# A change to a kernel

A Trainium2 kernel in raw Bass. Each change is traced through the code before it is run; then its result is given, and at the end why.

## The inputs

From the reference program:

~~~python
kernel_name = 'mk_seq_preln_d1_jaxref_r4_4c0f5b'
~~~

The reference program's inputs, by name, type and shape:

~~~text
L0_attn_x: float32 [2, 4096, 256]
L0_attn_Wq: float32 [256, 256]
L0_attn_Wk: float32 [256, 256]
L0_attn_Wv: float32 [256, 256]
L0_attn_Wo: float32 [256, 256]
L0_attn_Wf1: float32 [256, 16]
L0_attn_Wf2: float32 [16, 256]
L0_attn_Wg1: float32 [256, 16]
L0_attn_Wg2: float32 [16, 256]
L0_attn_norm_weight: float32 [256]
L0_ffn_w_q: float32 [256, 2048]
L0_ffn_bn_gamma: float32 [2048]
L0_ffn_bn_beta: float32 [2048]
L0_ffn_keys: float32 [8, 64, 2, 128]
L0_ffn_down_embed: float32 [4096, 256]
L0_ffn_up_embed: float32 [4096, 256]
~~~

## The kernel

This version passes the check below. Parts that the changes do not touch are left out, as marked.

~~~python
import concourse.bass as bass
from concourse import mybir
from contextlib import ExitStack
BATCH, SEQ, E = 2, 4096, 256
HEADS, D = 16, 16
P = 128
TOKENS = BATCH * SEQ
EG = E // P
TILE = 512
SUB = TILE // P
STEPS = SEQ // TILE
LN_EPS = 1e-5
FH, KD, TOPK, KEYS = 8, 128, 8, 64
QG = 2 * FH
QC = QG * KD
SIMS = QG * KEYS
EHI, ELO = 128, 32
CAND = 20
PAIRS = P // 2
NQ = 4
CP = PAIRS // NQ
DUP = 16
AG = P // 16
ROUTE = EHI + 2 * ELO + PAIRS + 2 + CAND
XSCALE = 1024.0
PSCALE = 16384.0
GSCALE = 2.0 ** -24
SIM_STEPS = 14
ROUNDER = 1.5 * 2.0 ** 23
SMALLEST = 2.0 ** -100
SUBTILES = TOKENS // P
# ... lines 32 to 35 left out
ALU = mybir.AluOpType
ACT = mybir.ActivationFunctionType
AX = mybir.AxisListType
PP_STEPS = 13
QUAD = 32
UNITS = EG * D
NS = 8
NPROD = 8
LAG = 6
def inner(ap, n):
    if len(ap.shape) == 2:
        return ap.rearrange("p (a o) -> p a o", o=1).broadcast_to([ap.shape[0], ap.shape[1], n])
    return ap.rearrange("p a (b o) -> p a b o", o=1).broadcast_to([*ap.shape, n])
def pairs(eng, dst, a, b):
    eng.tensor_tensor(dst[:, :, 0:8], inner(a[:, :, 0], 8), b[:, :, 0:8], ALU.add)
    eng.tensor_tensor(dst[:, :, 8:12], inner(a[:, :, 1], 4), b[:, :, 0:4], ALU.add)
    for r in (2, 3):
        eng.tensor_tensor(dst[:, :, 8 + 2 * r:10 + 2 * r], inner(a[:, :, r], 2), b[:, :, 0:2], ALU.add)
    eng.tensor_tensor(dst[:, :, 16:20], a[:, :, 4:8], inner(b[:, :, 0], 4), ALU.add)
def attention(nc, x, wq, wk, wv, wo, wf1, wf2, wg1, wg2, norm_w, c_ident, c_sel, c_red, c_bm, down, x1_dram, x2t_dram,
# ... lines 56 to 59 left out
    with ExitStack() as ctx:
        def sb(name, shape, dt=f32):
            return ctx.enter_context(nc.sbuf_tensor(name, shape, dt))
        def ps(name, shape):
            return ctx.enter_context(nc.psum_tensor(name, shape, f32))
        def sem(name):
            return ctx.enter_context(nc.semaphore(name))
# ... lines 67 to 171 left out
        CARRIES = UNITS // 4
        STACKED = 12 * 16
        WLOADS = 13
        def none_before(n):
            return isinstance(n, int) and n == 0
        def passes(eng, body):
            body(0, True, False)
            with nc.Fori(1, STEPS - 1, engines=bass.OrderedEngineSet([eng.engine]), hint_back_edge=True) as it:
                body(it, False, False)
            body(STEPS - 1, False, True)
# ... lines 182 to 195 left out
            def load_in(n, it, b):
                if not none_before(n):
                    sp.wait_ge(s_xn, n)
                sp.dma_start(x_in[:], x_v[b, :, bass.ds(it * SUB, SUB), :]).then_inc(s_xin, 16)
            def load_res(n, it, b):
                if not none_before(n):
                    sp.wait_ge(s_x1, n)
                sp.dma_start(x_res[:], x_v[b, :, bass.ds(it * SUB, SUB), :]).then_inc(s_xres, 16)
            def store(n, it, b):
                sp.wait_ge(s_x2t, n + 1)
                sp.dma_start(x2t_v[:, bass.ds(it * SUB + b * (SEQ // P), SUB), :, :], x2t[:]).then_inc(s_x2st, 16)
                sp.dma_start(x1_v[b, :, bass.ts(it, SUB), :], x1[:]).then_inc(s_x1st, 16)
# ... lines 208 to 239 left out
        def _(pool):
# ... lines 241 to 250 left out
            def head_rstd(n):
                pool.wait_ge(s_var, n + 1)
                nc.gpsimd.tensor_tensor(rstd[:], veps[:], mhalf[:], ALU.pow)
                pool.drain()
                nc.gpsimd.tensor_tensor(mr[:], mv[:, :, 0], rstd[:], ALU.mult)
                pool.drain()
                nc.gpsimd.tensor_tensor(nmr[:], zero[:], mr[:], ALU.subtract).then_inc(s_rstd, 1)
            def tail_rstd(n):
                pool.wait_ge(s_var2, n + 1)
                nc.gpsimd.tensor_tensor(rstd2[:], veps2[:], mhalf[:], ALU.pow)
                pool.drain()
                nc.gpsimd.tensor_tensor(mr2[:], mv2[:, :, 0], rstd2[:], ALU.mult)
                pool.drain()
                nc.gpsimd.tensor_tensor(nmr2[:], zero[:], mr2[:], ALU.subtract).then_inc(s_rstd2, 1)
            def rest(n, g):
                pool.wait_ge(s_ppfree, n * PP_STEPS + 3 + g)
                nc.gpsimd.tensor_tensor(v_r[:, g, :], v_f[:, g, :], v_p[:, 0, g, :], ALU.subtract).then_inc(s_vr, 1)
            def third_part(n, g):
                pool.wait_ge(s_v2, n * EG + g + 1)
                i = nc.gpsimd.tensor_tensor(v_p[:, 2, g, :], v_r[:, g, :], v_p[:, 1, g, :], ALU.subtract)
                if g == EG - 1:
                    i.then_inc(s_vsplit, 1)
            def heavy(n, b, tail, head):
                for u in range(UNITS):
                    pool.wait_ge(s_scan, n * UNITS + u + 1)
                    if u >= NPROD or not none_before(n):
                        pool.wait_ge(s_red, n * UNITS + u - NPROD + 1)
                    nc.gpsimd.tensor_tensor(prod[:, u % NPROD, :], state[:, u % NS, :], q_s[b][:, u // D, :],
# ... lines 279 to 292 left out
            def body(it, first, last):
                heavy(it * 2, 0, not first, True)
                heavy(it * 2 + 1, 1, True, not last)
# ... lines 296 to 298 left out
        def _(act):
            def evac(n, b, step, out, func, scale=1.0):
                act.wait_ge(s_ppfull, n * PP_STEPS + step + 1)
                nc.scalar.activation(out, pp[(b * PP_STEPS + step) % 2][0:out.shape[0], :], func,
                                     scale=scale).then_inc(s_ppfree, 1)
# ... lines 304 to 311 left out
            def tail_norm(n):
# ... lines 313 to 318 left out
                i.then_inc(s_x2, 1)
            def turned(n, b):
                for c in range(EG):
                    evac(n, b, c, xt[:, 0, c, :], ACT.Copy, XSCALE)
# ... lines 323 to 332 left out
            def second_part(n):
                for g in range(EG):
                    act.wait_ge(s_vr, n * EG + g + 1)
                    nc.scalar.activation(v_p[:, 1, g, :], v_r[:, g, :], ACT.Copy).then_inc(s_v2, 1)
            def query(n, b, g):
                evac(n, b, 5 + g, q_s[b][:, g, :], ACT.Silu, w_scl[:, 6:7])
            def keys(n, b, g):
                evac(n, b, 7 + g, k_s[b][:, g, :], ACT.Silu, w_scl[:, 7:8])
            def gates(n, b):
                for g in range(EG):
                    evac(n, b, 9 + g, f_s[b][:, g, :], ACT.Sigmoid)
                for g in range(EG):
                    evac(n, b, 11 + g, g_s[b][:, g, :], ACT.Sigmoid)
            def forget(n, b, g):
                if not (none_before(n) and g == 0):
                    act.wait_ge(s_scan, n * UNITS + g * D)
                nc.scalar.activation(fb[:], f_s[b][:, g, :], ACT.Copy).then_inc(s_fb, 1)
            def tail_sq(n, g):
                act.wait_ge(s_og, n * EG + g + 1)
                ts = slice(g * TILE, (g + 1) * TILE)
                nc.scalar.activation(sq[:, ts], og[:, ts], ACT.Square).then_inc(s_sq, 1)
            def tail_rms(n):
                act.wait_ge(s_ms, n + 1)
                nc.scalar.activation(sq[:], pm[:].rearrange("p c t -> p (c t)"), ACT.Ln, bias=eps[:, 0:1]).then_inc(s_lns, 1)
                act.wait_ge(s_lns, n + 1)
                nc.scalar.activation(sq[:], sq[:], ACT.Exp, scale=-0.5).then_inc(s_rms, 1)
# ... lines 359 to 366 left out
            def during(n, b, tail, head):
# ... lines 368 to 371 left out
                if head:
                    turned(n + 1, 1 - b)
                if tail:
                    tail_rms(n - 1)
# ... lines 376 to 396 left out
            for k, w in enumerate(w_all):
                nc.scalar.activation(w_parts[k][:, 0], w[:], ACT.Copy, scale=w_scl[:, k:k + 1]).then_inc(s_wh, 1)
            turned(0, 0)
            values(0, 0)
            query(0, 0, 0)
# ... lines 402 to 407 left out
            def body(it, first, last):
                n = it * 2
                during(n, 0, not first, True)
                during(n + 1, 1, True, not last)
# ... lines 412 to 417 left out
        def _(dve):
# ... lines 419 to 450 left out
            def head_stats(n, half):
                if half == 0:
                    dve.wait_ge(s_xin, n * 16 + 16)
                for s in (2 * half, 2 * half + 1):
                    nc.vector.bn_stats(st[:, s, :], x_in[:, s, :])
            def head_var(n):
                dve.drain()
                for s in range(SUB):
                    nc.vector.bn_aggr(mv[:, s, :], st[:, s, :])
                dve.drain()
                nc.vector.tensor_scalar(veps[:], mv[:, :, 1], LN_EPS, None, ALU.add).then_inc(s_var, 1)
            def head_low(n, b, c):
                dve.wait_ge(s_ppfree, n * PP_STEPS + c + 1)
                nc.vector.scalar_tensor_tensor(xt[:, 1, c, :], pp[(b * PP_STEPS + c) % 2][:], XSCALE, xt[:, 0, c, :],
                                               ALU.mult, ALU.subtract).then_inc(s_xl, 1)
            def tail_gate(n, b, g):
                dve.wait_ge(s_red, n * UNITS + (g + 1) * D)
                dve.wait_ge(s_ppfree, n * PP_STEPS + PP_STEPS)
                nc.vector.tensor_tensor(og[:, g * TILE:(g + 1) * TILE], o_ps[:], g_s[b][:, g, :],
                                        ALU.mult).then_inc(s_og, 1)
            def tail_ogn(n, g):
                if g == 0:
                    dve.wait_ge(s_rms, n + 1)
                ts = slice(g * TILE, (g + 1) * TILE)
                nc.vector.tensor_tensor(og[:, ts], og[:, ts], sq[:, ts], ALU.mult).then_inc(s_ogn, 1)
# ... lines 476 to 486 left out
            def tail_stats(n, half):
                dve.drain()
                for s in (2 * half, 2 * half + 1):
                    nc.vector.bn_stats(st2[:, s, :], x1[:, s, :])
            def tail_var(n):
                dve.drain()
                for s in range(SUB):
                    nc.vector.bn_aggr(mv2[:, s, :], st2[:, s, :])
                dve.drain()
                nc.vector.tensor_scalar(veps2[:], mv2[:, :, 1], LN_EPS, None, ALU.add).then_inc(s_var2, 1)
            def tail_low(n, c):
                if c == 0:
                    dve.wait_ge(s_x2h, n + 1)
                i = nc.vector.scalar_tensor_tensor(x2t[:, :, EG + c, :], pm[:, c, :].rearrange("p (s t) -> p s t", t=P), XSCALE,
                                                   x2t[:, :, c, :], ALU.mult, ALU.subtract)
                if c == EG - 1:
                    i.then_inc(s_x2t, 1)
            def tail_cacc(n):
                dve.wait_ge(s_cov, n + 1)
                for c in range(EG):
                    i = nc.vector.tensor_tensor(cacc[:, c, c * P:], pm[:, c, c * P:E + 1], cacc[:, c, c * P:], ALU.add)
                i.then_inc(s_cacc, 1)
            def kv_mult(n, b, u):
                dve.wait_ge(s_vb, n * UNITS + u + 1)
                if u >= 2 or not none_before(n):
                    dve.wait_ge(s_scan, n * UNITS + u - 1)
                nc.vector.tensor_tensor(kv[:, u % 2, :], vb[u % 2][:], k_s[b][:, u // D, :], ALU.mult).then_inc(s_kv, 1)
            def scan(n, b, u):
                dve.wait_ge(s_kv, n * UNITS + u + 1)
                if u % D == 0:
                    dve.wait_ge(s_fb, n * EG + u // D + 1)
                if u >= NS or not none_before(n):
                    dve.wait_ge(s_prod, n * UNITS + u - NS + 1)
                    dve.wait_ge(s_carry, n * CARRIES + (u - NS) // 4 + 1)
                nc.vector.tensor_tensor_scan(state[:, u % NS, :], fb[:], kv[:, u % 2, :],
                                             carry[b][:, u:u + 1], ALU.mult, ALU.add).then_inc(s_scan, 1)
            def save_carry(n, b, j):
                dve.wait_ge(s_scan, n * UNITS + 4 * j + 4)
                u = 4 * j
                nc.vector.tensor_copy(carry[b][:, u:u + 4], state[:, u % NS:u % NS + 4, TILE - 1]).then_inc(s_carry, 1)
# ... lines 527 to 558 left out
            def both(piece, *args):
                piece(*args, 0)
                piece(*args, 1)
# ... lines 562 to 566 left out
            def body(it, first, last):
                heavy(it * 2, 0, not first, True, not first, not last)
                heavy(it * 2 + 1, 1, True, not last, not first, not last)
# ... lines 570 to 580 left out
        def _(pe):
# ... lines 582 to 588 left out
            def pp_bank(n, b, step):
                if step >= 2 or not none_before(n):
                    pe.wait_ge(s_ppfree, n * PP_STEPS + step - 1)
                return pp[(b * PP_STEPS + step) % 2]
# ... lines 593 to 619 left out
            def tail_ms(n, g):
                pe.wait_ge(s_sq, n * EG + g + 1)
                if g == 0 and not none_before(n):
                    pe.wait_ge(s_cacc, n)
                i = nc.tensor.matmul(pm[:, g, :], bm[:], sq[:, g * TILE:(g + 1) * TILE], start=True, stop=True)
                if g == EG - 1:
                    i.then_inc(s_ms, 1)
# ... lines 627 to 635 left out
            def tail_x2t(n, c):
                if c == 0:
                    pe.wait_ge(s_x2, n + 1)
                for s in range(SUB):
                    i = nc.tensor.transpose(pm[:, c, s * P:(s + 1) * P], x2[:, s, c * P:(c + 1) * P], ident[:])
                i.then_inc(s_x2tp, 1)
# ... lines 642 to 649 left out
            def spread(n, b, u):
                if u >= 2 or not none_before(n):
                    pe.wait_ge(s_kv, n * UNITS + u - 1)
                nc.tensor.matmul(vb[u % 2][:], sel[:, u % 4, :], v_s[b][:, u % D // 4, u // D, :], start=True,
                                 stop=True).then_inc(s_vb, 1)
            def reduce(n, u):
                pe.wait_ge(s_prod, n * UNITS + u + 1)
                if u % D == 0 and not (none_before(n) and u == 0):
                    pe.wait_ge(s_og, n * EG + u // D)
                nc.tensor.matmul(o_ps[:], red[:, u % D, :], prod[:, u % NPROD, :],
                                 start=u % D == 0, stop=u % D == D - 1).then_inc(s_red, 1)
# ... lines 661 to 692 left out
            def body(it, first, last):
                heavy(it * 2, 0, not first, True, not first)
                heavy(it * 2 + 1, 1, True, not last, not first)
# ... lines 696 to 711 left out
def fold(nc, fw_q, gamma, beta, keys, up, c_route, cacc, stage, res):
    m_w, m_c, ones3, ident, down_t, up_s, iota, iotav, iotac, fold_f, sides, scl = res
    with ExitStack() as ctx:
        def sb(name, shape, dt=f32):
            return ctx.enter_context(nc.sbuf_tensor(name, shape, dt))
        def ps(name, shape):
            return ctx.enter_context(nc.psum_tensor(name, shape, f32))
        def sem(name):
            return ctx.enter_context(nc.semaphore(name))
# ... lines 721 to 766 left out
        s_ds = sem("f_ds")
        s_uh = sem("f_uh")
        s_us = sem("f_us")
        s_mh = sem("f_mh")
        s_ms = sem("f_ms")
        block = ctx.enter_context(nc.Block())
        LOADS = 5
        NKEYT = QG // 8
        NWT = QG // 2
        NDT = EG * ELO // 4
        BY_ACT = NKEYT + NWT
        NUP = 4
        @block.sync
        def _(sp):
            sp.dma_start(fq[:], fw_q.rearrange("(c p) n -> p c n", p=P)).then_inc(s_ld, 16)
            sp.dma_start(kn[:], keys.rearrange("h k p d -> k h p d")).then_inc(s_ld, 16)
            sp.dma_start(gam[:], gamma.rearrange("(g p) -> p g", p=P), allow_slow_non_contiguous=True).then_inc(s_ld, 16)
            sp.dma_start(bet[:], beta.rearrange("(g p) -> p g", p=P), allow_slow_non_contiguous=True).then_inc(s_ld, 16)
            sp.dma_start(route[:], c_route).then_inc(s_ld, 16)
            sp.wait_ge(s_de, NDT)
            sp.dma_start(stage[:], up.rearrange("(p l) c -> p l c", l=ELO)).then_inc(s_up, 16)
        @block.gpsimd
        def _(pool):
            nc.gpsimd.memset(mh[:], -0.5).then_inc(s_pw, 1)
            pool.wait_ge(s_pw, 1)
            pool.wait_ge(s_v, 3)
            nc.gpsimd.tensor_tensor(s_bn[:], var[:], mh[:], ALU.pow).then_inc(s_pw, 1)
        @block.scalar
        def _(act):
# ... lines 796 to 814 left out
            for j in range(NUP):
# ... lines 816 to 818 left out
                ls = slice(j * ELO // NUP, (j + 1) * ELO // NUP)
                nc.scalar.activation(up_s[:, 0, ls], stage[:, ls], ACT.Copy, scale=scl[:, 4:5]).then_inc(s_uh, 1)
        @block.tensor
        def _(pe):
            step = [0]
            def take(i):
                i.then_inc(s_pe, 1)
                step[0] += 1
            def free():
                if 2 <= step[0] < BY_ACT + 2:
                    pe.wait_ge(s_ea, step[0] - 1)
                elif step[0] >= 2:
                    pe.wait_ge(s_ev, step[0] - 1 - BY_ACT)
                return bank[step[0] % 2]
            def largest(k):
                pe.wait_ge(s_mx, k + 1)
                nc.tensor.transpose(ps_mx[0:1, 0:P], mx[:, 2:3], ident[:]).then_inc(s_mt, 1)
                pe.wait_ge(s_sc, k + 1)
                nc.tensor.matmul(ps_mx[:, 256:258], onesr[:], mx1[:, 2:4], start=True, stop=True).then_inc(s_bc, 1)
# ... lines 838 to 907 left out
        def _(dve):
            step = [BY_ACT]
            def full():
                dve.wait_ge(s_pe, step[0] + 1)
                step[0] += 1
                return bank[(step[0] - 1) % 2]
            def magnitude(matrix):
                nc.vector.tensor_reduce(mx[:, 2:3], matrix, AX.X, ALU.max, apply_absolute_value=True).then_inc(s_mx, 1)
# ... lines 916 to 941 left out
            for j in range(NDT):
                dve.wait_ge(s_dh, j + 1)
                c, l4 = j % EG, j // EG
                nc.vector.scalar_tensor_tensor(down_t[:, 1, c, l4 * 4:l4 * 4 + 4, :].rearrange("p a b -> p (a b)"),
                                               bank[2 + j % 2][:], scl[:, 0:1],
                                               down_t[:, 0, c, l4 * 4:l4 * 4 + 4, :].rearrange("p a b -> p (a b)"),
                                               ALU.mult, ALU.subtract).then_inc(s_dl, 1)
            nc.vector.tensor_copy(cacc[:, 1, 0:P], full()[:, 0:P]).then_inc(s_ev, 1)
            nc.vector.tensor_copy(mrow[0:1, :], full()[0:1, 0:E]).then_inc(s_ev, 1)
            dve.drain()
            b = full()
            nc.vector.scalar_tensor_tensor(cc[:], cacc[:, :, 0:E], 1.0 / TOKENS,
                                           b[:, 0:EG * E].rearrange("p (c e) -> p c e", e=E),
                                           ALU.mult, ALU.subtract).then_inc(s_ev, 1)
            dve.drain().then_inc(s_v, 1)
            for j in range(NWT):
                if j == 0:
                    dve.wait_ge(s_ea, BY_ACT)
                nc.vector.tensor_tensor(yw[:, j % 2].rearrange("p a b -> p (a b)"), full()[:],
                                        wt[:, j * 2:j * 2 + 2, :].rearrange("p a b -> p (a b)"), ALU.mult).then_inc(s_ev, 1)
                dve.drain()
                nc.vector.tensor_reduce(var[:, j * 2:j * 2 + 2], yw[:, j % 2], AX.X, ALU.add)
            dve.drain()
            nc.vector.tensor_scalar(var[:], var[:], 0.0, LN_EPS, ALU.max, ALU.add).then_inc(s_v, 1)
            nc.vector.tensor_copy(mean[:], full()[:, 0:QG]).then_inc(s_ev, 1)
            dve.wait_ge(s_pw, 2)
            nc.vector.tensor_tensor(s_bn[:], s_bn[:], gam[:], ALU.mult)
            dve.drain()
            nc.vector.tensor_tensor(mean[:], mean[:], s_bn[:], ALU.mult)
            nc.vector.tensor_tensor(kts[:], kt[:], inner(s_bn[:], KEYS), ALU.mult)
            dve.drain()
            nc.vector.tensor_tensor(cst[:], bet[:], mean[:], ALU.subtract)
            dve.drain()
            nc.vector.tensor_copy(cst3[:], inner(cst[:], 3))
            dve.drain().then_inc(s_v, 1)
            dve.wait_ge(s_up, 16)
            magnitude(stage[:].rearrange("p a b -> p (a b)"))
            scale(2, 1).then_inc(s_us, 1)
            dve.wait_ge(s_mf, 4)
            magnitude(mf[:].rearrange("p a b -> p (a b)"))
            for half in range(2):
                dve.wait_ge(s_mm, 4 + half + 1)
                nc.vector.tensor_copy(cf[:, half * 512:(half + 1) * 512], bank[half][0:3, :])
            scale(1, 2).then_inc(s_ms, 1)
            dve.drain()
            nc.vector.tensor_scalar(cf[:], cf[:], scl[0:3, 2:3], XSCALE, ALU.mult, ALU.mult)
            dve.drain()
            nc.vector.tensor_copy(c1[:], cf[:])
            dve.drain()
            nc.vector.tensor_tensor(cr[:], cf[:], c1[:], ALU.subtract)
            dve.drain()
            nc.vector.tensor_copy(c2[:], cr[:])
            dve.drain()
            nc.vector.tensor_tensor(c3[:], cr[:], c2[:], ALU.subtract)
            nc.vector.tensor_scalar(m_c[:], c1[:], ident[0:3, 0:1], None, ALU.mult)
            dve.drain()
            nc.vector.scalar_tensor_tensor(m_c[:], c2[:], ident[0:3, 1:2], m_c[:], ALU.mult, ALU.add)
            dve.drain()
            nc.vector.scalar_tensor_tensor(m_c[:], c3[:], ident[0:3, 2:3], m_c[:], ALU.mult, ALU.add)
            for j in range(NUP):
                if j == 1:
                    dve.wait_ge(s_mh, 1)
                    nc.vector.scalar_tensor_tensor(m_w[:, 1], mf[:], scl[:, 2:3], m_w[:, 0], ALU.mult, ALU.subtract)
                dve.wait_ge(s_uh, j + 1)
                ls = slice(j * ELO // NUP, (j + 1) * ELO // NUP)
                nc.vector.scalar_tensor_tensor(up_s[:, 1, ls], stage[:, ls], scl[:, 4:5], up_s[:, 0, ls],
                                               ALU.mult, ALU.subtract)
            nc.vector.tensor_scalar(scl[:, 6:7], scl[:, 1:2], 1.0 / XSCALE, None, ALU.mult)
            nc.vector.tensor_scalar(scl[:, 7:8], scl[:, 3:4], 1.0 / XSCALE, None, ALU.mult)
            nc.vector.tensor_scalar(scl[:, 8:9], scl[:, 0:1], GSCALE, None, ALU.mult)
            nc.vector.scalar_tensor_tensor(scl[:, 9:10], scl[:, 1:2], 1.0 / (GSCALE * PSCALE), scl[:, 5:6], ALU.mult, ALU.mult)
def experts(nc, x1_dram, x2t_dram, out, stage, res):
    m_w, m_c, ones3, ident, down_t, up_s, iota, iotav, iotac, fold_f, sides, scl = res
    x1_v = x1_dram.rearrange("(m p) e -> p m e", p=P)
    x2t_v = x2t_dram.rearrange("m p k t -> p m k t")
    with ExitStack() as ctx:
        def sb(name, shape, dt=f32):
            return ctx.enter_context(nc.sbuf_tensor(name, shape, dt))
        def ps(name, shape):
            return ctx.enter_context(nc.psum_tensor(name, shape, f32))
        def sem(name):
            return ctx.enter_context(nc.semaphore(name))
        xs = [sb(f"exs{i}", [P, 2, EG, P], f16) for i in range(2)]
        xt = [sb(f"ext{i}", [P, 2, EG, P], f16) for i in range(2)]
        x1 = [sb(f"ex1{i}", [P, E]) for i in range(2)]
        y = [sb(f"ey{i}", [P, E]) for i in range(2)]
        held = sb("held", [P, 1])
        held_p = sb("held_p", [P, 1])
        held_q = sb("held_q", [P, 1])
        s8 = sb("s8", [P, QG, TOPK])
        i8 = sb("i8", [P, QG, TOPK], u32)
        ix = sb("ix", [P, FH, TOPK])
        iy = sb("iy", [P, FH, TOPK])
        cand = sb("cand", [P, FH, CAND])
        code = sb("code", [P, FH, CAND])
        top = sb("top", [P, FH, TOPK])
        pos = sb("pos", [P, FH, TOPK], u32)
        posh = sb("posh", [P, FH, TOPK], f16)
        oh = sb("oh", [P, FH, TOPK, CAND], f16)
        ohc = sb("ohc", [P, FH, TOPK, CAND])
        ex = sb("ex", [P, FH, TOPK])
        rs = sb("rs", [P, FH])
        pf = sb("pf", [P, FH, TOPK])
        ecode = sb("ecode", [P, FH * TOPK])
        eh = sb("eh", [P, FH * TOPK])
        el = sb("el", [P, FH * TOPK])
        rt = sb("rt", [P, 4, FH * TOPK], f16)
        rtp = sb("rtp", [P, 4, 2, FH * TOPK], f16)
        rtt = [sb(f"rtt{c}", [P, 4, CP, DUP], f16) for c in range(NQ)]
        uh = [sb(f"uh{c}", [P, CP, EHI], f16) for c in range(NQ)]
        vl = [sb(f"vl{c}", [P, 2, CP, 2 * ELO], f16) for c in range(NQ)]
        gp = [sb(f"gp{i}", [P, 2, ELO, P], f16) for i in range(2)]
        gh = [stage[:].rearrange("p (i l) (b t) -> p i (l b) t", i=2, t=P)[:, i].rearrange(
            "p (k l) (b t) -> p k (l b) t", k=AG, t=16) for i in range(2)]
        ps_s = ps("ps_s", [P, SIMS])
        ps_h = [ps(f"ps_h{i}", [P, 4, P]) for i in range(2)]
        ps_a = [ps(f"ps_a{i}", [P, 2, 8, ELO]) for i in range(2)]
        ps_t = ps("ps_t", [P, 512])
        ps_o = ps("ps_o", [P, 512])
        s_xs = [sem(f"e_xs{i}") for i in range(2)]
        s_xt = [sem(f"e_xt{i}") for i in range(2)]
        s_x1 = [sem(f"e_x1{i}") for i in range(2)]
        s_st = sem("e_st")
        s_sim = sem("e_sim")
        s_simu = sem("e_simu")
        s_top = sem("e_top")
        s_exp = sem("e_exp")
        s_oh = sem("e_oh")
        s_dec = sem("e_dec")
        s_ohc = sem("e_ohc")
        s_ec = sem("e_ec")
        s_pf = sem("e_pf")
        s_rt = sem("e_rt")
        s_rtp = sem("e_rtp")
        s_tr = sem("e_tr")
        s_rtt = sem("e_rtt")
        s_uh = sem("e_uh")
        s_oc = sem("e_oc")
        s_a = sem("e_a")
        s_g = sem("e_g")
        s_h = sem("e_h")
        s_gh = sem("e_gh")
        s_gp = sem("e_gp")
        s_gl = sem("e_gl")
        s_o = sem("e_o")
        s_y = sem("e_y")
        SIM_AT = (0, 0, 0, 0, 0, 0, 5, 10, SIM_STEPS)
        def reach(eng, sem_, n):
            if not (isinstance(n, int) and n <= 0):
                eng.wait_ge(sem_, n)
        def later(it, i, k):
            return it + (i + k) // 2, (i + k) % 2
        def early(m):
            return isinstance(m, int) and m < 2
        def passes(eng, period):
            def body(it, first, left):
                for i in range(2):
                    period(it * 2 + i, it, i, first and i == 0, left - i)
            body(0, True, SUBTILES)
            with nc.Fori(1, SUBTILES // 2 - 2, engines=bass.OrderedEngineSet([eng.engine]), hint_back_edge=True) as it:
                body(it, False, SUBTILES)
            body(SUBTILES // 2 - 2, False, 4)
            body(SUBTILES // 2 - 1, False, 2)
        block = ctx.enter_context(nc.Block())
        @block.sync
        def _(sp):
            def load_xs(m, i):
                reach(sp, s_sim, m - 1)
                sp.dma_start(xs[i][:].rearrange("p a c t -> p (a c t)"),
                             x2t_v[:, bass.ds(m, 1), :, :].rearrange("p m k t -> p (m k t)")).then_inc(s_xs[i], 16)
            def load_xt(m, i):
                reach(sp, s_h, (m - 1) * AG)
                sp.dma_start(xt[i][:].rearrange("p a c t -> p (a c t)"),
                             x2t_v[:, bass.ds(m, 1), :, :].rearrange("p m k t -> p (m k t)")).then_inc(s_xt[i], 16)
            def load_x1(m, i):
                reach(sp, s_y, m - 1)
                sp.dma_start(x1[i][:], x1_v[:, bass.ds(m, 1), :].rearrange("p m e -> p (m e)")).then_inc(s_x1[i], 16)
            def store(m, i):
                sp.wait_ge(s_y, m + 1)
                sp.dma_start(out[bass.ts(m, P), :], y[i][:]).then_inc(s_st, 16)
            load_xs(0, 0)
            load_xs(1, 1)
            load_xt(0, 0)
            load_xt(1, 1)
            load_xs(2, 0)
            load_xs(3, 1)
            def period(m, it, i, first, left):
                if left > 2:
                    load_xt(m + 2, i)
                if left > 4:
                    load_xs(m + 4, i)
                load_x1(m, i)
                if not early(m):
                    store(m - 2, i)
            passes(sp, period)
            store(SUBTILES - 2, 0)
            store(SUBTILES - 1, 1)
            sp.wait_ge(s_st, 16 * SUBTILES)
        @block.gpsimd
        def _(pool):
            def decode(m):
                pool.wait_ge(s_simu, m + 1)
                nc.gpsimd.tensor_tensor(held_p[:], held_q[:], held_q[:], ALU.mult)
                nc.gpsimd.tensor_scalar(ix[:], i8[:, 0:FH, :], float(KEYS), None, ALU.mult)
                nc.gpsimd.tensor_copy(iy[:], i8[:, FH:QG, :])
                pool.drain()
                pairs(nc.gpsimd, code, ix[:], iy[:])
                pool.drain().then_inc(s_dec, 1)
            def lookup(m, half):
                if half == 0:
                    pool.wait_ge(s_oh, m + 1)
                    reach(pool, s_ec, m)
                hs = slice(half * FH // 2, (half + 1) * FH // 2)
                nc.gpsimd.tensor_tensor(ohc[:, hs], oh[:, hs], code[:, hs].rearrange("p h (o c) -> p h o c", o=1).broadcast_to(
                    [P, FH // 2, TOPK, CAND]), ALU.mult).then_inc(s_ohc, 1)
            def routed(m):
                pool.wait_ge(s_ec, m + 1)
                pool.wait_ge(s_pf, m + 1)
                reach(pool, s_rtp, m)
                nc.gpsimd.tensor_tensor(held_p[:], held_q[:], held_q[:], ALU.mult)
                nc.gpsimd.tensor_copy(rt[:, 2], pf[:].rearrange("p h k -> p (h k)"))
                nc.gpsimd.tensor_scalar(eh[:], ecode[:], 1.0 / ELO, None, ALU.mult)
                pool.drain()
                nc.gpsimd.tensor_tensor(rt[:, 3], pf[:].rearrange("p h k -> p (h k)"), rt[:, 2], ALU.subtract)
                nc.gpsimd.tensor_scalar(eh[:], eh[:], -(ELO - 1) / (2.0 * ELO), ROUNDER, ALU.add, ALU.add)
                pool.drain()
                nc.gpsimd.tensor_scalar(eh[:], eh[:], -ROUNDER, None, ALU.add)
                pool.drain()
                nc.gpsimd.tensor_copy(rt[:, 0], eh[:])
                nc.gpsimd.tensor_scalar(el[:], eh[:], float(ELO), None, ALU.mult)
                pool.drain()
                nc.gpsimd.tensor_tensor(rt[:, 1], ecode[:], el[:], ALU.subtract).then_inc(s_rt, 1)
            def low(m, i, j, left):
                pool.wait_ge(s_gp, m * AG + j + 1)
                if left > 1 or j < 5:
                    if j % 2:
                        pool.wait_ge(s_uh, NQ * m + (j + 1) // 2 + 2)
                    else:
                        pool.wait_ge(s_oc, NQ * m + j // 2 + 2)
                ts = slice(j * 16, (j + 1) * 16)
                nc.gpsimd.tensor_tensor(gp[i][:, 1, :, ts], gh[i][:, j], gp[i][:, 0, :, ts], ALU.subtract).then_inc(s_gl, 1)
            nc.gpsimd.memset(held_q[:], 1.0)
            pool.drain()
            for m in range(2):
                decode(m)
                lookup(m, 0)
                lookup(m, 1)
                routed(m)
            decode(2)
            def period(m, it, i, first, left):
                if left > 2:
                    lookup(m + 2, 0)
                low(m, i, 0, left)
                if left > 2:
                    lookup(m + 2, 1)
                low(m, i, 1, left)
                if left > 2:
                    routed(m + 2)
                low(m, i, 2, left)
                low(m, i, 3, left)
                if left > 3:
                    decode(m + 3)
                for j in range(4, AG):
                    low(m, i, j, left)
            passes(pool, period)
        @block.scalar
        def _(act):
            def softmax_exp(m):
                act.wait_ge(s_top, m + 1)
                nc.scalar.activation(ex[:], ex[:], ACT.Exp, scale=scl[:, 7:8]).then_inc(s_exp, 1)
            def pad(m):
                act.wait_ge(s_rt, m + 1)
                reach(act, s_tr, m)
                for b in range(2):
                    last = nc.scalar.activation(rtp[:, :, b, :], rt[:], ACT.Copy, scale=sides[:, b:b + 1])
                last.then_inc(s_rtp, 1)
            def turned(m, c):
                if c == 0:
                    act.wait_ge(s_tr, m + 1)
                reach(act, s_oc, NQ * (m - 1) + c + 1)
                part = ps_t[:, 0:4 * PAIRS].rearrange("p (a b) -> p a b", a=4)[:, :, c * CP:(c + 1) * CP]
                nc.scalar.activation(rtt[c][:], inner(part, DUP), ACT.Copy).then_inc(s_rtt, 1)
            def gelu(m, i, j):
                act.wait_ge(s_h, m * AG + j + 1)
                if j == 0:
                    reach(act, s_gl, (m - 1) * AG)
                nc.scalar.activation(gh[i][:, :, 4 * j:4 * j + 4, :].rearrange("p k l t -> p l k t"),
                                     ps_h[j % 2][:].rearrange("p l (k t) -> p l k t", t=16),
                                     ACT.Gelu_apprx_tanh, scale=scl[:, 6:7]).then_inc(s_gh, 1)
            def high(m, i, j):
                act.wait_ge(s_g, m * AG + j + 1)
                if j == 0:
                    reach(act, s_o, m - 1)
                ts = slice(j * 16, (j + 1) * 16)
                nc.scalar.activation(gp[i][:, 0, :, ts], gh[i][:, j], ACT.Copy).then_inc(s_gp, 1)
            for j in range(AG):
                gelu(0, 0, j)
            softmax_exp(0)
            pad(0)
            softmax_exp(1)
            turned(0, 0)
            turned(0, 1)
            pad(1)
            softmax_exp(2)
            def period(m, it, i, first, left):
                for j in range(AG):
                    high(m, i, j)
                    if j in (0, 2):
                        turned(m, 2 + j // 2)
                    if left > 1:
                        if j in (4, 6):
                            turned(m + 1, j // 2 - 2)
                        gelu(m + 1, 1 - i, j)
                    if left > 3 and j == 5:
                        softmax_exp(m + 3)
                    if left > 2 and j == 7:
                        pad(m + 2)
            passes(act, period)
        @block.tensor
        def _(pe):
            def sims(m, it, i, lo, hi):
                if lo == hi:
                    return
                if lo == 0:
                    pe.wait_ge(s_xs[i], it * 16 + 16)
                    reach(pe, s_simu, m)
                for step in range(lo, hi):
                    side, k = step // 7, step % 7
                    cols = slice(side * 512, (side + 1) * 512)
                    if k == 0:
                        last = nc.tensor.matmul(ps_s[:, cols], ones3[:], m_c[:, cols], start=True, stop=False)
                    else:
                        c, (xpart, wpart) = (k - 1) // 3, ((0, 0), (0, 1), (1, 0))[(k - 1) % 3]
                        last = nc.tensor.matmul(ps_s[:, cols], xs[i][:, xpart, c, :], m_w[:, wpart, c, cols], start=False,
                                                stop=k == 6)
                if hi == SIM_STEPS:
                    last.then_inc(s_sim, 1)
            def turn(m):
                pe.wait_ge(s_rtp, m + 1)
                reach(pe, s_rtt, NQ * m)
                for q in range(4):
                    last = nc.tensor.matmul(ps_t[:, q * PAIRS:(q + 1) * PAIRS], rtp[:, q].rearrange("p b k -> p (b k)"), fold_f[:],
                                            start=True, stop=True)
                last.then_inc(s_tr, 1)
            def hidden(m, it, i, j):
                if j == 0:
                    pe.wait_ge(s_xt[i], it * 16 + 16)
                reach(pe, s_gh, m * AG + j - 1)
                for k in range(4):
                    out_k, l = ps_h[j % 2][:, k, :], 4 * j + k
                    for c in range(EG):
                        nc.tensor.matmul(out_k, down_t[:, 0, c, l, :], xt[i][:, 0, c, :], start=c == 0, stop=False)
                        nc.tensor.matmul(out_k, down_t[:, 0, c, l, :], xt[i][:, 1, c, :], start=False, stop=False)
                        last = nc.tensor.matmul(out_k, down_t[:, 1, c, l, :], xt[i][:, 0, c, :], start=False,
                                                stop=c == EG - 1)
                last.then_inc(s_h, 1)
            def weights(m, j):
                c = j // 2
                if j % 2 == 0:
                    pe.wait_ge(s_oc, NQ * m + c + 1)
                reach(pe, s_g, m * AG + j - 1)
                for n in range(8):
                    p = (j % 2) * 8 + n
                    to = ps_a[j % 2][:, :, n, :]
                    for part in range(2):
                        last = nc.tensor.matmul(to, uh[c][:, p, :], vl[c][:, part, p, :].rearrange("p (b l) -> p b l", l=ELO),
                                                start=part == 0, stop=part == 1)
                last.then_inc(s_a, 1)
            def combine(m, i, j):
                if j == 0:
                    pe.wait_ge(s_gl, m * AG + AG)
                    reach(pe, s_y, m)
                for l in range(4 * j, 4 * j + 4):
                    nc.tensor.matmul(ps_o[:, 0:E], gp[i][:, 0, l, :], up_s[:, 0, l, :], start=l == 0, stop=False)
                    nc.tensor.matmul(ps_o[:, 0:E], gp[i][:, 0, l, :], up_s[:, 1, l, :], start=False, stop=False)
                    last = nc.tensor.matmul(ps_o[:, 0:E], gp[i][:, 1, l, :], up_s[:, 0, l, :], start=False, stop=l == ELO - 1)
                if j == AG - 1:
                    last.then_inc(s_o, 1)
            sims(0, 0, 0, 0, SIM_STEPS)
            for j in range(AG):
                hidden(0, 0, 0, j)
            sims(1, 0, 1, 0, SIM_STEPS)
            turn(0)
            sims(2, 1, 0, 0, SIM_STEPS)
            sims(3, 1, 1, 0, SIM_STEPS)
            def period(m, it, i, first, left):
                if not early(m):
                    combine(m - 2, i, AG - 1)
                for j in range(AG):
                    weights(m, j)
                    if left > 1 and j == 4:
                        turn(m + 1)
                    if left > 4:
                        sims(m + 4, *later(it, i, 4), SIM_AT[j], SIM_AT[j + 1])
                    if left > 1:
                        hidden(m + 1, *later(it, i, 1), j)
                    if j and not first:
                        combine(m - 1, 1 - i, j - 1)
            passes(pe, period)
            combine(SUBTILES - 2, 0, AG - 1)
            for j in range(AG):
                combine(SUBTILES - 1, 1, j)
        @block.vector
        def _(dve):
            def largest(m):
                dve.wait_ge(s_sim, m + 1)
                nc.vector.memset(held[:], 0.0)
                for g in range(QG):
                    nc.vector.max(s8[:, g, :], ps_s[:, g * KEYS:(g + 1) * KEYS])
            def sums(m):
                dve.drain()
                pairs(nc.vector, cand, s8[:, 0:FH, :], s8[:, FH:QG, :])
            def indices(m, lo, hi):
                if lo == 0:
                    reach(dve, s_dec, m)
                    nc.vector.memset(held[:], 0.0)
                for g in range(lo, hi):
                    last = nc.vector.max_index(i8[:, g, :], s8[:, g, :], ps_s[:, g * KEYS:(g + 1) * KEYS])
                if hi == QG:
                    last.then_inc(s_simu, 1)
            def best(m):
                for h in range(FH):
                    nc.vector.max(top[:, h, :], cand[:, h, :])
                dve.drain()
                nc.vector.tensor_tensor(ex[:], top[:], inner(top[:, :, 0], TOPK), ALU.subtract).then_inc(s_top, 1)
            def places(m):
                for h in range(FH):
                    nc.vector.max_index(pos[:, h, :], top[:, h, :], cand[:, h, :])
            def marks(m):
                dve.drain()
                nc.vector.tensor_copy(posh[:], pos[:])
                dve.drain()
                reach(dve, s_ohc, 2 * m)
                nc.vector.tensor_tensor(oh[:], inner(posh[:], CAND),
                                        iotac[:].rearrange("p (o a c) -> p o a c", o=1, a=1).broadcast_to([P, FH, TOPK, CAND]),
                                        ALU.is_equal).then_inc(s_oh, 1)
            def normal(m):
                dve.wait_ge(s_exp, m + 1)
                nc.vector.tensor_reduce(rs[:], ex[:], AX.X, ALU.add)
                dve.drain()
                nc.vector.reciprocal(rs[:], rs[:])
                dve.drain()
                reach(dve, s_rt, m)
                nc.vector.scalar_tensor_tensor(pf[:], ex[:], PSCALE, inner(rs[:], TOPK), ALU.mult, ALU.mult).then_inc(s_pf, 1)
            def experts_of(m):
                dve.wait_ge(s_ohc, 2 * m + 2)
                reach(dve, s_rt, m)
                nc.vector.tensor_reduce(ecode[:].rearrange("p (h k) -> p h k", k=TOPK), ohc[:], AX.X, ALU.add).then_inc(s_ec, 1)
            def whole(table):
                n = table.shape[1]
                return table[:].rearrange("p (o b d) -> p o b d", o=1, d=DUP).broadcast_to([P, CP, n // DUP, DUP])
            def along(c, row, n):
                return rtt[c][:, row].rearrange("p b (o d) -> p b o d", o=1).broadcast_to([P, CP, n // DUP, DUP])
            def split(ap):
                return ap.rearrange("p b (n d) -> p b n d", d=DUP)
            def high_hot(m, c):
                dve.wait_ge(s_rtt, NQ * m + c + 1)
                reach(dve, s_a, (m - 1) * AG + 2 * c + 2)
                nc.vector.tensor_tensor(split(uh[c][:]), whole(iota), along(c, 0, EHI), ALU.is_equal).then_inc(s_uh, 1)
            def low_hot(m, c):
                nc.vector.tensor_tensor(split(vl[c][:, 1]), whole(iotav), along(c, 1, 2 * ELO), ALU.is_equal)
                dve.drain()
                nc.vector.tensor_tensor(split(vl[c][:, 0]), split(vl[c][:, 1]), along(c, 2, 2 * ELO), ALU.mult)
                nc.vector.tensor_tensor(split(vl[c][:, 1]), split(vl[c][:, 1]), along(c, 3, 2 * ELO), ALU.mult).then_inc(s_oc, 1)
            def gate(m, i, j):
                dve.wait_ge(s_a, m * AG + j + 1)
                if j == 0:
                    dve.wait_ge(s_gh, m * AG + AG)
                nc.vector.scalar_tensor_tensor(gh[i][:, j], ps_a[j % 2][:].rearrange("p b n l -> p l (b n)"), scl[:, 8:9],
                                               gh[i][:, j], ALU.mult, ALU.mult).then_inc(s_g, 1)
            def finish(m, it, i):
                dve.wait_ge(s_o, m + 1)
                dve.wait_ge(s_x1[i], it * 16 + 16)
                reach(dve, s_st, m * 16)
                nc.vector.scalar_tensor_tensor(y[i][:], ps_o[:, 0:E], scl[:, 9:10], x1[i][:], ALU.mult, ALU.add).then_inc(s_y, 1)
            for m in range(3):
                largest(m)
                sums(m)
                indices(m, 0, QG)
                dve.drain()
                best(m)
                places(m)
                normal(m)
                marks(m)
                if m < 2:
                    experts_of(m)
            high_hot(0, 0)
            low_hot(0, 0)
            high_hot(0, 1)
            def period(m, it, i, first, left):
                gate(m, i, 0)
                if not early(m):
                    finish(m - 2, *later(it, i, -2))
                if left > 3:
                    largest(m + 3)
                low_hot(m, 1)
                gate(m, i, 1)
                if left > 3:
                    indices(m + 3, 0, 8)
                    sums(m + 3)
                high_hot(m, 2)
                gate(m, i, 2)
                if left > 2:
                    experts_of(m + 2)
                if left > 3:
                    indices(m + 3, 8, 11)
                low_hot(m, 2)
                gate(m, i, 3)
                if left > 3:
                    indices(m + 3, 11, QG)
                high_hot(m, 3)
                gate(m, i, 4)
                if left > 3:
                    best(m + 3)
                low_hot(m, 3)
                gate(m, i, 5)
                if left > 3:
                    places(m + 3)
                if left > 1:
                    high_hot(m + 1, 0)
                gate(m, i, 6)
                if left > 3:
                    normal(m + 3)
                if left > 1:
                    low_hot(m + 1, 0)
                gate(m, i, 7)
                if left > 3:
                    marks(m + 3)
                if left > 1:
                    high_hot(m + 1, 1)
            passes(dve, period)
            finish(SUBTILES - 2, SUBTILES // 2 - 1, 0)
            finish(SUBTILES - 1, SUBTILES // 2 - 1, 1)
def build(nc, x, wq, wk, wv, wo, wf1, wf2, wg1, wg2, norm_w, fw_q, gamma, beta, keys, down, up,
          c_ident, c_sel, c_red, c_bm, c_route, out):
    x1_dram = nc.dram_tensor("x1_dram", (TOKENS, E), f32, kind="Internal").ap()
    x2t_dram = nc.dram_tensor("x2t_dram", (SUBTILES, P, 2 * EG, P), f16, kind="Internal").ap()
    with ExitStack() as ctx:
        cacc = ctx.enter_context(nc.sbuf_tensor("cacc", [P, EG, E + 1], f32))
        ident = ctx.enter_context(nc.sbuf_tensor("ident", [P, P], f32))
        stage = ctx.enter_context(nc.sbuf_tensor("stage", [P, ELO, E], f32))
        attention(nc, x, wq, wk, wv, wo, wf1, wf2, wg1, wg2, norm_w, c_ident, c_sel, c_red, c_bm, down, x1_dram, x2t_dram,
                  cacc, ident, stage)
        def sb(name, shape, dt=f32):
            return ctx.enter_context(nc.sbuf_tensor(name, shape, dt))
        res = (
            sb("m_w", [P, 2, EG, SIMS], f16),
            sb("m_c", [3, SIMS], bf16),
            sb("ones3", [3, P], bf16),
            ident,
            sb("down_t", [P, 2, EG, ELO, EHI], f16),
            sb("up_s", [P, 2, ELO, E], f16),
            sb("iota", [P, EHI], f16),
            sb("iotav", [P, 2 * ELO], f16),
            sb("iotac", [P, CAND], f16),
            sb("fold_f", [P, PAIRS], f16),
            sb("sides", [P, 2]),
            sb("scl", [P, 10]),
        )
        fold(nc, fw_q, gamma, beta, keys, up, c_route, cacc, stage, res)
        experts(nc, x1_dram, x2t_dram, out.rearrange("b t e -> (b t) e"), stage, res)
INPUTS = ["L0_attn_x", "L0_attn_Wq", "L0_attn_Wk", "L0_attn_Wv", "L0_attn_Wo", "L0_attn_Wf1", "L0_attn_Wf2", "L0_attn_Wg1",
          "L0_attn_Wg2", "L0_attn_norm_weight", "L0_ffn_w_q", "L0_ffn_bn_gamma", "L0_ffn_bn_beta", "L0_ffn_keys",
          "L0_ffn_down_embed", "L0_ffn_up_embed"]
def constants():
    import numpy as np
    k, m = np.arange(P)[:, None, None], np.arange(P)[None, None, :]
    dv = np.arange(D)[None, :, None]
    row, i = np.arange(3 * QUAD)[:, None, None] % QUAD, np.arange(4)[None, :, None]
    sel = (row // 4 == m // D) & (row % 4 == i)
    red = (k // D == m // D) & (m % D == dv)
    bm = np.arange(P)[:, None] // D == np.arange(P)[None, :] // D
    tok, second = np.arange(P), np.arange(P) % 16 // 8
    route = np.zeros((P, ROUTE))
    route[:, 0:EHI] = np.arange(EHI)
    route[:, EHI:EHI + 2 * ELO] = np.arange(2 * ELO) - ELO * (tok[:, None] >= FH * TOPK)
    route[:, EHI + 2 * ELO:EHI + 2 * ELO + PAIRS] = (tok // 16 * 8 + tok % 8)[:, None] == np.arange(PAIRS)
    route[:, ROUTE - CAND - 2] = second == 0
    route[:, ROUTE - CAND - 1] = second == 1
    route[:, ROUTE - CAND:] = np.arange(CAND)
    f = np.float32
    return {
        "c_ident": np.eye(P, dtype=f),
        "c_sel": sel.reshape(3 * QUAD, -1).astype(f),
        "c_red": red.reshape(P, -1).astype(f) * f(D ** -0.5),
        "c_bm": bm.astype(f) * f(1.0 / D),
        "c_route": route.astype(f),
    }
def kernel(**inputs):
    import numpy as np
    import concourse.bacc as bacc
    from concourse.bass_utils import run_bass_kernel_spmd
    nc = bacc.Bacc("TRN2", target_bir_lowering=False, num_devices=1)
    arrays = {f"in_{n}": np.ascontiguousarray(inputs[n]) for n in INPUTS} | constants()
    wv = arrays["in_L0_attn_Wv"].reshape(E, EG, HEADS // EG, 4, 4).transpose(0, 1, 3, 2, 4)
    arrays["in_L0_attn_Wv"] = np.ascontiguousarray(wv.reshape(E, E))
    args = [nc.dram_tensor(n, a.shape, mybir.dt.from_np(a.dtype), kind="ExternalInput").ap() for n, a in arrays.items()]
    args.append(nc.dram_tensor("out_x", (BATCH, SEQ, E), f32, kind="ExternalOutput").ap())
    build(nc, *args)
    r = run_bass_kernel_spmd(nc, [arrays], core_ids=[0])
    return r.results[0]["out_x"]
~~~

## The check

Each version is built for the chip and then run in the instruction-level simulator with its race detector on. The run must end, and the outputs must be finite and agree with the reference within bounds. A version can fail by a data race, a semaphore race, a deadlock, NaN or inf, wrong values, a read of memory that it has not written, or a refusal by the build. The simulator fills memory that was never written with NaN and refuses most reads of bytes that still belong to an earlier tile.

## Change 1, to the kernel above

~~~diff
--- before.py
+++ after.py
@@ -1173,11 +1173,11 @@
                 nc.gpsimd.tensor_tensor(rt[:, 1], ecode[:], el[:], ALU.subtract).then_inc(s_rt, 1)
             def low(m, i, j, left):
                 pool.wait_ge(s_gp, m * AG + j + 1)
-                if left > 1 or j < 5:
+                if left > 1 or j < 4:
                     if j % 2:
-                        pool.wait_ge(s_uh, NQ * m + (j + 1) // 2 + 2)
+                        pool.wait_ge(s_oc, NQ * m + j // 2 + 3)
                     else:
-                        pool.wait_ge(s_oc, NQ * m + j // 2 + 2)
+                        pool.wait_ge(s_uh, NQ * m + j // 2 + 3)
                 ts = slice(j * 16, (j + 1) * 16)
                 nc.gpsimd.tensor_tensor(gp[i][:, 1, :, ts], gh[i][:, j], gp[i][:, 0, :, ts], ALU.subtract).then_inc(s_gl, 1)
             nc.gpsimd.memset(held_q[:], 1.0)
@@ -1241,16 +1241,17 @@
             softmax_exp(1)
             turned(0, 0)
             turned(0, 1)
+            turned(0, 2)
             pad(1)
             softmax_exp(2)
             def period(m, it, i, first, left):
                 for j in range(AG):
                     high(m, i, j)
-                    if j in (0, 2):
-                        turned(m, 2 + j // 2)
+                    if j == 1:
+                        turned(m, 3)
                     if left > 1:
-                        if j in (4, 6):
-                            turned(m + 1, j // 2 - 2)
+                        if j in (3, 5, 7):
+                            turned(m + 1, j // 2 - 1)
                         gelu(m + 1, 1 - i, j)
                     if left > 3 and j == 5:
                         softmax_exp(m + 3)
@@ -1329,7 +1330,7 @@
                     combine(m - 2, i, AG - 1)
                 for j in range(AG):
                     weights(m, j)
-                    if left > 1 and j == 4:
+                    if left > 1 and j == 3:
                         turn(m + 1)
                     if left > 4:
                         sims(m + 4, *later(it, i, 4), SIM_AT[j], SIM_AT[j + 1])
@@ -1428,47 +1429,48 @@
             high_hot(0, 0)
             low_hot(0, 0)
             high_hot(0, 1)
+            low_hot(0, 1)
             def period(m, it, i, first, left):
                 gate(m, i, 0)
                 if not early(m):
                     finish(m - 2, *later(it, i, -2))
                 if left > 3:
                     largest(m + 3)
-                low_hot(m, 1)
+                high_hot(m, 2)
                 gate(m, i, 1)
                 if left > 3:
+                    sums(m + 3)
                     indices(m + 3, 0, 8)
-                    sums(m + 3)
-                high_hot(m, 2)
+                low_hot(m, 2)
                 gate(m, i, 2)
                 if left > 2:
                     experts_of(m + 2)
                 if left > 3:
                     indices(m + 3, 8, 11)
-                low_hot(m, 2)
+                high_hot(m, 3)
                 gate(m, i, 3)
                 if left > 3:
                     indices(m + 3, 11, QG)
-                high_hot(m, 3)
+                low_hot(m, 3)
                 gate(m, i, 4)
                 if left > 3:
                     best(m + 3)
-                low_hot(m, 3)
+                if left > 1:
+                    high_hot(m + 1, 0)
                 gate(m, i, 5)
                 if left > 3:
                     places(m + 3)
                 if left > 1:
-                    high_hot(m + 1, 0)
+                    low_hot(m + 1, 0)
                 gate(m, i, 6)
                 if left > 3:
                     normal(m + 3)
-                if left > 1:
-                    low_hot(m + 1, 0)
-                gate(m, i, 7)
-                if left > 3:
                     marks(m + 3)
                 if left > 1:
                     high_hot(m + 1, 1)
+                gate(m, i, 7)
+                if left > 1:
+                    low_hot(m + 1, 1)
             passes(dve, period)
             finish(SUBTILES - 2, SUBTILES // 2 - 1, 0)
             finish(SUBTILES - 1, SUBTILES // 2 - 1, 1)
~~~

### Trace

1. Hunks, in the diff's order.
- Pool `low`: the guard becomes `j < 4`, odd j waits on `s_oc`, even j on `s_uh`, with new targets.
- ACT prologue: adds `turned(0, 2)`, touching `rtt[2]`, `ps_t` and `s_rtt`.
- ACT period: `turned(m, 3)` moves to j=1, and `turned(m + 1, 0..2)` to j=3, 5, 7.
- PE: `turn(m + 1)` moves from j=4 to j=3, touching `ps_t`, `rtp` and `s_tr`.
- DVE: `low_hot(0, 1)` joins the prologue; each `high_hot`/`low_hot` moves one slot earlier; `sums` goes before `indices`, and `marks` before gate 7. Touched: `uh`, `vl`, `cand`, `s8`, `pos`, `oh`.

2. Are the counts still in index order? `s_rtt` now rises by prologue 0,1,2, then per period (m,3), (m+1,0), (m+1,1), (m+1,2). For m=0 that is 3, then 4, 5, 6, 7. `turned(1, 3)` in period 1 makes 8. `high_hot(m, c)` waits `NQ * m + c + 1`, so value 5 means `turned(1, 0)`, as intended. On DVE, `s_uh` and `s_oc` rise (0,0), (0,1), then (m,2), (m,3), (m+1,0), (m+1,1). Every count still names its own chunk, and each semaphore has one incrementing engine.

3. Can `turn(m + 1)` overwrite `ps_t` before ACT has read it? It does `reach(pe, s_rtt, NQ * m)` with its argument m+1, so 4m+4. That value is reached only by `turned(m, 3)` at ACT j=1. For m=0 the wait is 4, and the four reads of tile 0 are those increments. Conversely `turned(m + 1, 0)` waits `s_tr >= m + 2`, and the later chunks follow it on ACT, whose queue is strict FIFO. The PSUM bank is therefore handed over both ways.

4. Can `rtt[c]` be overwritten too soon? `turned(m + 1, c)` waits `s_oc >= NQ * m + c + 1`. At j=7 with c=2 this is 4m+3, the increment of `low_hot(m, 2)`, the last reader of `rtt[2]`. `turned(m, 3)` waits 4m, that is `low_hot(m-1, 3)`. In the prologue `turned(0, 2)` has n=-1, which `reach` skips; nothing has used the buffer yet. `turned(0, 3)` has n=0 and is skipped likewise.

5. Can the earlier one-hot writes hit a matmul still reading? `high_hot(m + 1, 1)` waits `s_a >= 8m + 4`, set by `weights(m, 3)`, the last reader of `uh[1]` and `vl[1]`. `high_hot(m, 2)` waits 8(m-1)+6, set by `weights(m-1, 5)`. `low_hot` has no wait of its own, but follows its `high_hot` on DVE. `weights(m, 2)` waits `s_oc >= 4m + 2`, now met at the end of period m-1, or by the prologue for m=0. The reads and overwrites are covered.

6. DVE dependences after the reordering. `sums` opens with `dve.drain()` after `largest` wrote `s8`, so both `pairs` and the following `max_index` read drained data. `cand` reaches `best` past the drain inside `low_hot(m, 2)`. `best` drains before `ex` and before `places` reads `top`. `marks` drains before reading `pos`, and again before using `posh`. It still waits `s_ohc >= 2(m+3)`, so Pool has finished with `oh`. `normal` keeps both drains. The Trainium skill's VectorE page warns that consecutive DVE instructions alone do not make a read-after-write safe; a drain lies between each moved pair.

7. Does DVE wait for ACT work that waits for a later gate? `high_hot(m, 3)` follows gate 2 and needs `turned(m, 3)` at ACT j=1, behind `high(m, 1)`, which needs gate 1. `high_hot(m + 1, 0)` follows gate 4 and needs `turned(m + 1, 0)`, behind `high(m, 3)` and gate 3. `high_hot(m + 1, 1)` follows gate 6 and needs ACT j=5, behind gate 5. `high_hot(m, 2)` needs ACT j=7 of period m-1. Every required gate is earlier on DVE.

8. Does the ACT–PE pair close a cycle? ACT j=3 waits for PE's `turn(m + 1)`, placed after `weights(m, 3)` and before `hidden(m + 1, 3)`. PE reaches it needing gates up to (m,1), `hidden(m + 1, 2)` needing `gelu(m + 1, 0)`, and `turned(m, 3)`; all are ahead of ACT j=3. `turn` also needs `pad(m + 1)`, issued at the end of ACT's previous period, or in the prologue for m=0. Its source `routed(m + 1)` belongs to Pool's period m-1. After `turn`, `hidden(m + 1, 3)` needs `gelu(m + 1, 1)`, also already ahead. PE's `sims` begins at j=5, when `indices(m + 3)` has passed before gate 4. No back edge appears.

9. Pool's waits, period m: j=0 `s_uh` 4m+3; j=1 `s_oc` 4m+3; j=2 `s_uh` 4m+4; j=3 `s_oc` 4m+4; j=4 `s_uh` 4m+5; j=5 `s_oc` 4m+5; j=6 `s_uh` 4m+6; j=7 `s_oc` 4m+6. Is 4m+6 too late? That is `low_hot(m + 1, 1)` at the end of DVE's period m. What needs Pool's j=7? `gelu(m + 2, 0)` in ACT period m+1 and `combine(m, ..., 0)` on PE at j=1 of m+1. Neither precedes gate (m,7): `weights(m, 7)` asks only `s_g >= 8m + 6`, and ACT's period m needs `s_gl` only up to 8m. This wait clears.

10. Pool against DVE in the other direction. `experts_of(m + 2)` after gate 2 waits for `lookup(m + 2, 1)`, behind `low(m, 0)`, which needs `high_hot(m, 2)` before gate 1. `routed(m + 2)` follows `low(m, 1)`, needing `low_hot(m, 2)` before gate 2; its `s_ec` then comes from `experts_of`. `normal(m + 3)` needs that `routed`, and comes after gate 6. `indices(m + 3)` needs `decode(m + 2)`, in Pool's period m-1 after `low(m-1, 3)`, whose `s_oc` target 4m was met before gate (m-1,4). `decode(m + 3)` waits for `indices`, before gate 4. `marks(m + 3)` needs only `lookup(m + 2, 1)`.

11. Ends. In the last period, m=63 and left=1. Pool waits 255, 255, 256, 256 and then only on `s_gp`; DVE's totals of `s_uh` and `s_oc` are 256. For m=62, j=7 asks 254, given by `low_hot(63, 1)` under `left > 1`. ACT makes `turned(63, 0..2)` in period 62 and `turned(63, 3)` in period 63. In the loop m is a register from 2 on, so all targets of the waits touched by this change are positive. The wait dropped at left=1, j=4 orders no data: `s_gp` already follows `gate` and `high`, and `high` at j=0 waits `s_o` for `gp[i]`.

12. Prologue: ACT's added `turned(0, 2)` has no wait beyond that of `turned(0, 0)`, so `pad(1)` and `softmax_exp(2)` are not held. DVE's `low_hot(0, 1)` comes right after `high_hot(0, 1)`, which waited for `rtt[1]`. No operand shape or allocation changed; every moved call keeps its engine and memory.

13. Weighing: the schedule shifts by one slot consistently on four engines. The riskiest new access is `turn(m + 1)` writing `ps_t` one step sooner, closed by `reach(pe, s_rtt, NQ * m)`; the riskiest wait is Pool's 4m+6, which nothing within the same DVE period depends on. The left-out lines lie outside `experts`. The forecast is a pass.

Verdict before the run: it passes the check (chance of passing: 93 in 100).

### Result

The version passed the check. It also gave the right result on a Trainium2 chip.

## Why change 1 passed

A near version failed with a data race:

~~~text
RaceCondition: Single-core race (core 0)
READ(s8) without proper synchronization with prior op WRITE(s8) which is DVE instruction #1937, but this READ is only synchronized with DVE instructions through #1932.
Prior Instruction I-11082 : DVE Max out=[dt.float32@s8_set:[[128, 128], [1, 8]]] in=[dt.float32@ps_s_set:[[1024, 128], [1, 64]]] 
Current Instruction I-11104 : DVE MaxIndex out=[dt.uint32@i8_set:[[128, 128], [1, 8]]] in=[dt.float32@s8_set:[[128, 128], [1, 8]], dt.float32@ps_s_set:[[1024, 128], [1, 64]]] 
~~~

From that version to this one:

~~~diff
--- before.py
+++ after.py
@@ -1027,5 +1027,4 @@
         y = [sb(f"ey{i}", [P, E]) for i in range(2)]
         held = sb("held", [P, 1])
-        held_i = sb("held_i", [P, 1])
         held_p = sb("held_p", [P, 1])
         held_q = sb("held_q", [P, 1])
@@ -1357,5 +1356,5 @@
                 if lo == 0:
                     reach(dve, s_dec, m)
-                    nc.vector.memset(held_i[:], 0.0)
+                    nc.vector.memset(held[:], 0.0)
                 for g in range(lo, hi):
                     last = nc.vector.max_index(i8[:, g, :], s8[:, g, :], ps_s[:, g * KEYS:(g + 1) * KEYS])
@@ -1441,6 +1440,6 @@
                 gate(m, i, 1)
                 if left > 3:
+                    sums(m + 3)
                     indices(m + 3, 0, 8)
-                    sums(m + 3)
                 low_hot(m, 2)
                 gate(m, i, 2)
~~~

The easiest place to break was `s8` on the Vector engine. `largest(m + 3)` writes it with `nc.vector.max`, and `indices` reads it with `nc.vector.max_index`. In the first kernel `indices` came ahead of `sums`, protected by the `dve.drain()` inside `low_hot(m, 1)`, which stood between `largest` and gate 1. The change puts `high_hot(m, 2)` there, and that has no drain. Its waits on `s_rtt` and `s_a`, and the gate's on `s_a`, order ACT and PE work, not the newest Max instructions.

Here `sums(m + 3)` now runs first, and its opening `dve.drain()` covers both `pairs` and every following `max_index`.

The near version kept `indices(m + 3, 0, 8)` ahead of `sums(m + 3)`. Its message names that pair: MaxIndex I-11104 reads `s8`, written by Max I-11082, DVE instruction #1937, while the read is synchronized only through #1932.

The deciding rule comes from the message and agrees with the Trainium skill's VectorE page: queue order alone does not make a same-engine read-after-write safe. That page also measured that one intervening DVE op removes the staleness it saw. Several stood between here, so the near version was likely harmless on a chip (not run).

The trace in hindsight. Step 6 decided it: "`sums` opens with `dve.drain()` after `largest` wrote `s8`, so both `pairs` and the following `max_index` read drained data". That is exactly the protection the near version lacked. Recounting confirms Pool's targets from 4m+3 to 4m+6, the last-tile values 255, 255, 256, 256, and 254 for tile 62. Step 13 ranked the `ps_t` handover and Pool's 4m+6 wait as riskiest; both do hold, but the near run shows the `s8` order was the closer call. The run settles the absence of a deadlock doubted in steps 7 to 10. No step in `experts` rested on a left-out line.

To carry over. When one-hot or similar calls are reshuffled between a Vector write and a Vector read, check whether the call moved out carried the only `dve.drain()` between them, and find the drain, or the wait that covers the write, that replaces it.
